# A change to a kernel

A Trainium2 kernel in Tile. Each change is traced through the code before it is run; then its result is given, and at the end why.

## The inputs

The reference program's inputs, by name, type and shape:

~~~text
x: float32 [2, 256, 256]
ctx_1024: float32 [2, 4096, 256]
mask_BxS2_bk0: bool [2, 4096]
mask_BxS2_ik0: int32 [2, 4096]
L0_xattn_Wq: float32 [256, 256]
L0_xattn_bq: float32 [256]
L0_xattn_Wk: float32 [256, 256]
L0_xattn_bk: float32 [256]
L0_xattn_Wv: float32 [256, 256]
L0_xattn_bv: float32 [256]
L0_xattn_Wo: float32 [256, 256]
L0_xattn_bo: float32 [256]
L0_attn_scale1: float32 [256]
L0_attn_scale2: float32 [256]
L0_attn_gamma: float32 [256]
L0_attn_qkv_w: float32 [768, 256]
L0_attn_proj_w: float32 [256, 256]
L0_attn_proj_b: float32 [256]
L0_attn_conv1_w: float32 [512, 256]
L0_attn_conv1_b: float32 [512]
L0_attn_conv2_w: float32 [256, 512]
L0_attn_conv2_b: float32 [256]
L0_ffn_w1_w: float32 [1024, 256]
L0_ffn_w1_s: float32 [1024]
L0_ffn_w2_w: float32 [1024, 256]
L0_ffn_w2_s: float32 [1024]
L0_ffn_h1_w: float32 [1024, 1024]
L0_ffn_h1_s: float32 [1024]
L0_ffn_h2_w: float32 [1024, 1024]
L0_ffn_h2_s: float32 [1024]
L0_ffn_w3_w: float32 [256, 1024]
L0_ffn_w3_s: float32 [256]
L1_xattn_Wq: float32 [256, 256]
L1_xattn_bq: float32 [256]
L1_xattn_Wk: float32 [256, 256]
L1_xattn_bk: float32 [256]
L1_xattn_Wv: float32 [256, 256]
L1_xattn_bv: float32 [256]
L1_attn_Wq: float32 [256, 256]
L1_attn_Wk: float32 [256, 256]
L1_attn_Wv: float32 [256, 256]
L1_attn_gamma: float32 [1]
L1_ffn_gate_w: float32 [8, 256]
L1_ffn_w_gate: float32 [8, 128, 256]
L1_ffn_w_up: float32 [8, 128, 256]
L1_ffn_w_down: float32 [8, 256, 128]
L2_xattn_Wq: float32 [256, 256]
L2_xattn_bq: float32 [256]
L2_xattn_Wk: float32 [256, 256]
L2_xattn_bk: float32 [256]
L2_xattn_Wv: float32 [256, 256]
L2_xattn_bv: float32 [256]
L2_attn_W_k: float32 [256, 256]
L2_attn_W_v: float32 [256, 256]
L2_attn_W_o: float32 [256, 256]
L2_ffn_router_w: float32 [256, 8]
L2_ffn_router_b: float32 [8]
L2_ffn_routed_w1: float32 [8, 256, 128]
L2_ffn_routed_w3: float32 [8, 256, 128]
L2_ffn_routed_w2: float32 [8, 128, 256]
L2_ffn_shared_w1: float32 [2, 256, 128]
L2_ffn_shared_w3: float32 [2, 256, 128]
L2_ffn_shared_w2: float32 [2, 128, 256]
L3_xattn_q_w: float32 [256, 256]
L3_xattn_q_b: float32 [256]
L3_xattn_k_w: float32 [256, 256]
L3_xattn_k_b: float32 [256]
L3_xattn_v_w: float32 [256, 256]
L3_xattn_v_b: float32 [256]
L3_attn_Wq: float32 [256, 256]
L3_attn_Wk: float32 [256, 256]
L3_attn_Wv: float32 [512, 256]
L3_attn_Wg: float32 [512, 256]
L3_attn_Wo: float32 [256, 512]
L3_attn_gnorm_w: float32 [128]
L3_ffn_wq: float32 [256, 256]
L3_ffn_bq: float32 [256]
L3_ffn_wk: float32 [256, 256]
L3_ffn_bk: float32 [256]
L3_ffn_wv: float32 [256, 256]
L3_ffn_bv: float32 [256]
L3_ffn_wo: float32 [256, 256]
L3_ffn_bo: float32 [256]
L3_ffn_ln1_g: float32 [256]
L3_ffn_ln1_b: float32 [256]
L3_ffn_ln2_g: float32 [256]
L3_ffn_ln2_b: float32 [256]
L3_ffn_wr: float32 [256, 8]
L3_ffn_w1: float32 [8, 256, 1024]
L3_ffn_b1: float32 [8, 1024]
L3_ffn_w2: float32 [8, 1024, 256]
L3_ffn_b2: float32 [8, 256]
~~~

## The kernel

This version passes the check below. Parts that the changes do not touch are left out, as marked.

~~~python
from contextlib import ExitStack, contextmanager
import numpy as np
import concourse.bacc as bacc
import concourse.bass as bass
import concourse.tile as tile
from concourse import mybir
from concourse.bass_utils import run_bass_kernel_spmd
F32 = mybir.dt.float32
F32R = mybir.dt.float32r
U8 = mybir.dt.uint8
I32 = mybir.dt.int32
AF = mybir.ActivationFunctionType
ALU = mybir.AluOpType
AX = mybir.AxisListType
PSUM = bass.MemoryType.PSUM
DRAM = bass.MemoryType.DRAM
P = 128
B, S, D, L = 2, 256, 256, 4096
NTOK = B * S
NT = NTOK // P
HEADS, HD = 16, 16
STRIP = 32
GRP = 4
SLOT = 1024
BIG = 1.0e30
def rows128(m):
    r, n = m.shape
    return m.reshape(r // P, P, n).transpose(1, 0, 2)
def half_swapped(w):
    return np.roll(w.reshape(4, 2, 32, -1), 1, axis=1).reshape(w.shape)
def experts(w):
    return w.transpose(1, 0, 2).reshape(w.shape[1], -1)
def _slots():
    s = []
    def slot(*parts):
        s.append(parts)
    def two(name, n, layout):
        for i in range(2):
            slot((f"{name}.{i}", 2, n, lambda a, i=i: layout(a)[:, :, i * n : (i + 1) * n]))
    def deep(name, layout):
        for i in range(2):
            slot((f"{name}.{i}", 4, 256, lambda a, i=i: layout(a)[:, 4 * i : 4 * i + 4]))
# ... lines 43 to 59 left out
    for h in ("h1", "h2"):
        for i in range(8):
            slot((f"f0.{h}.{i}", 8, 128, lambda a, h=h, i=i: rows128(a[f"L0_ffn_{h}_w"].T)[:, :, i * P : (i + 1) * P]))
    deep("f0.w3", lambda a: rows128(a["L0_ffn_w3_w"].T))
    for x, key in (("x1", "L1_xattn"), ("x2", "L2_xattn")):
        slot(
# ... lines 66 to 87 left out
    two("f2.w1", 512, lambda a: rows128(experts(a["L2_ffn_routed_w1"])))
    two("f2.w3", 512, lambda a: rows128(experts(a["L2_ffn_routed_w3"])))
    deep("f2.w2", lambda a: a["L2_ffn_routed_w2"].transpose(1, 0, 2))
    slot(
# ... lines 92 to 115 left out
SLOTS = _slots()
COLS = [
# ... lines 118 to 144 left out
ROWS = [
# ... lines 146 to 148 left out
    ("a0.gamma", 256, "L0_attn_gamma"),
    ("f0.w3", 256, "L0_ffn_w3_s"),
    ("x1.bv", 256, "L1_xattn_bv"),
    ("x2.bv", 256, "L2_xattn_bv"),
# ... lines 153 to 162 left out
def _consts():
    p = np.arange(P)
    eye = np.eye(P, dtype=np.float32)
    tri = (p[:, None] <= p[None, :]).astype(np.float32)
    diag = (p[:, None] // HD == p[None, :] // HD).astype(np.float32)
    slot = np.broadcast_to(p.astype(np.float32), (P, P))
# ... lines 169 to 179 left out
    return [
        ("eye", eye),
        ("first", first),
        ("tri", tri),
# ... lines 184 to 190 left out
def _places(sizes):
    at, places = 0, {}
    for name, n in sizes:
        places[name] = (at, n)
        at += n
    return places, at
COL_AT, NCOL = _places([(n, k) for n, k, _ in COLS])
ROW_AT, NROW = _places([(n, k) for n, k, _ in ROWS])
CONST_AT, NCONST = _places([(n, c.shape[1]) for n, c in _consts()])
def host_arrays(a):
    w = np.zeros((len(SLOTS), P, SLOT), np.float32)
    for i, parts in enumerate(SLOTS):
        at = 0
        for _, r, n, layout in parts:
# ... lines 205 to 207 left out
    for name, k, layout in COLS:
        v = layout(a)
        cols[:, COL_AT[name][0] : COL_AT[name][0] + k] = v.reshape(k, P).T if v.ndim == 1 else v.reshape(P, k)
    ctx = a["ctx_1024"].reshape(B * L, D)
    return {
# ... lines 213 to 219 left out
        "rows": np.concatenate([a[key].reshape(-1) for _, _, key in ROWS])[None, :],
        "consts": np.ascontiguousarray(np.concatenate([c for _, c in _consts()], axis=1)),
    }
class Pair:
    def __init__(self, h, l, both=None):
        self.h, self.l, self.both = h, l, both
    def __getitem__(self, at):
        return Pair(self.h[at], self.l[at])
    def rearrange(self, *a, **k):
        return Pair(self.h.rearrange(*a, **k), self.l.rearrange(*a, **k))
    @property
    def shape(self):
        return self.h.shape
class Lane:
    def __init__(self, top, name, side):
        self.top, self.name, self.side = top, name, side
        self.tc, self.nc, self.ins = top.tc, top.nc, top.ins
        self.sm = top.ctx.enter_context(self.tc.tile_pool(name=f"{name}sm", bufs=2))
        self.n, self.flip = 0, 0
        self.mm_tags, self.mm_turn = ["mm"], 0
        self.score_tags, self.score_turn = [(self, "mm")], 0
    def t(self, pool, shape, tag, dt=F32, **k):
        self.n += 1
        return pool.tile(shape, dt, tag=tag, name=f"{self.name}{tag}_{self.n}", **k)
    def t2(self, pool, shape, tag, **k):
        both = self.t(pool, [shape[0], 2] + list(shape[1:]), tag, F32R, **k)
        return Pair(both[:, 0], both[:, 1], both)
    @contextmanager
    def pool(self, name, **k):
        with self.tc.tile_pool(name=f"{self.name}{name}", side=self.side, **k) as pool:
            yield pool
    def mm(self):
        self.mm_turn = (self.mm_turn + 1) % len(self.mm_tags)
        return self.t(self.ps, [P, 512], self.mm_tags[self.mm_turn])
    def mm2(self):
        return self.mm().rearrange("p (a n) -> p a n", a=2)
    @staticmethod
    def slot(name):
        return next((i, s) for i, s in enumerate(SLOTS) if s[0][0] == name)
    def weights(self, *names, lo=None):
        wraw, wp = self.wraw, self.wp
        i, parts = self.slot(names[0])
        assert tuple(x[0] for x in parts) == names
        used = sum(r * n for _, r, n, _ in parts)
        raw = self.t(wraw, [P, SLOT], "wr")[:, :used]
        self.nc.sync.dma_start(raw, self.ins["w"][i, :, :used])
        w = self.t2(wp, [P, SLOT], "w")[:, :used]
        self.split(w, raw, lo=lo or self.top.w_lo())
        got, at = [], 0
        for _, r, n, _ in parts:
            got.append([w[:, at + k * n : at + (k + 1) * n] for k in range(r)])
            at += r * n
        return got
    def weights_plain(self, name, pool):
        i, ((_, r, n, _),) = self.slot(name)
        raw = self.t(pool, [P, SLOT], "wplain", bufs=6)
        self.nc.sync.dma_start(raw, self.ins["w"][i])
        return raw.rearrange("p (a n) -> p a n", a=r)
    def col(self, name, i=0, n=1):
        at = COL_AT[name][0] + i
        return self.top.cols[:, at : at + n]
    def row(self, name, pool, tag=None):
        at, n = ROW_AT[name]
        r = self.t(pool, [P, n], tag or f"row_{name}", bufs=1)
        self.nc.sync.dma_start(r, self.ins["rows"][0:1, at : at + n].to_broadcast([P, n]))
        return r
    def const(self, pool, name):
        at, n = CONST_AT[name]
        c = self.t(pool, [P, n], f"c_{name}", bufs=1)
        self.nc.sync.dma_start(c, self.ins["consts"][:, at : at + n])
        return c
    def copy(self, out, in_):
        self.flip ^= 1
        if self.flip:
            self.nc.vector.tensor_copy(out, in_)
        else:
            self.nc.scalar.copy(out, in_)
    def split(self, dst, src, bias=None, scale=None, lo=None):
        nc = self.nc
        if scale is not None:
            nc.scalar.activation(dst.h, src, AF.Copy, scale=scale)
            nc.vector.scalar_tensor_tensor(dst.l, src, scale, dst.h, ALU.mult, ALU.subtract)
        elif bias is not None:
            nc.scalar.activation(dst.h, src, AF.Identity, bias=bias)
            nc.vector.scalar_tensor_tensor(dst.l, src, bias, dst.h, ALU.add, ALU.subtract)
        else:
            nc.scalar.copy(dst.h, src)
            if lo is nc.gpsimd:
                lo.tensor_tensor(dst.l, src, dst.h.bitcast(F32), ALU.subtract)
            else:
                nc.vector.tensor_sub(dst.l, src, dst.h)
    def mm3(self, out, a, b, start, stop):
        for i, (x, y) in enumerate(((a.h, b.h), (a.h, b.l), (a.l, b.h))):
            self.nc.tensor.matmul(out, lhsT=x, rhs=y, start=start and i == 0, stop=stop and i == 2)
    def power(self, out, in_):
        self.nc.gpsimd.tensor_tensor(out, in_, self.top.mhalf[:, : in_.shape[1]], ALU.pow)
    def layernorm(self, x, pool, tag="xn", bufs=1, second=None):
        nc = self.nc
        st = self.t(self.sm, [P, 2, 6], "bn_st")
        mv = self.t(self.sm, [P, 2, 2], "bn_mv")
        for i in range(2):
            nc.vector.bn_stats(st[:, i, :], x[:, i, :])
            nc.vector.bn_aggr(mv[:, i, :], st[:, i, :])
        n = 2 if second is None else 4
        ve = self.t(self.sm, [P, n], f"bn_ve{n}")
        if second is not None:
            nc.vector.tensor_scalar(ve[:, 2:], mv[:, :, 1], second[1], second[2], ALU.mult, ALU.add)
        nc.vector.tensor_scalar(ve[:, :2], mv[:, :, 1], 1e-5, None, ALU.add)
        rs = self.t(self.sm, [P, n], f"bn_rs{n}")
        self.power(rs, ve)
        xn = [self.t(pool, [P, 2, D], tag, bufs=bufs)]
        if second is not None:
            xn.insert(0, self.t(pool, [P, 2, D], second[0], bufs=bufs))
        for j, y in enumerate(xn):
            r = rs[:, n - 2 - 2 * j :]
            for i in range(2):
                nc.vector.tensor_scalar(y[:, i, :], x[:, i, :], mv[:, i, 0:1], r[:, i : i + 1], ALU.subtract, ALU.mult)
        return xn[0] if second is None else xn[::-1]
    def transpose2(self, x, c):
        ps = self.mm2()
        for a in range(2):
            for i in range(2):
                self.nc.tensor.transpose(ps[:, a, i * P : (i + 1) * P], x[:, i, (c + a) * P : (c + a + 1) * P], self.top.eye)
        return ps
    def transposed(self, x, pool, tag, n=2, scale=None, bias=None, plain=None, bufs=1):
        nc = self.nc
        xT = self.t2(pool, [P, n, S], tag, bufs=bufs)
        for c in range(0, n, 2):
            ps = self.transpose2(x, c)
            if scale is not None:
                u = self.t(pool, [P, 2, S], tag + "s", bufs=1)
                for a in range(2):
                    if bias is None:
                        nc.vector.tensor_scalar(u[:, a, :], ps[:, a, :], self.col(scale, c + a), None, ALU.mult)
                    else:
                        nc.vector.tensor_scalar(u[:, a, :], ps[:, a, :], self.col(scale, c + a), self.col(bias, c + a), ALU.mult, ALU.add)
                ps = u
            if plain is not None:
                nc.scalar.copy(plain[:, c : c + 2, :], ps)
            self.split(xT[:, c : c + 2, :], ps)
        return xT
    def proj_t(self, w, xT, m, n=2):
        ps = self.mm2()
        for a in range(n):
            for c, wc in enumerate(w):
                self.mm3(ps[:, a, :], wc[:, (m + a) * P : (m + a + 1) * P], xT[:, c, :], c == 0, c == len(w) - 1)
        return ps
    def proj(self, w, xT):
        ps = self.mm2()
        for t in range(2):
            for c, wc in enumerate(w):
                self.mm3(ps[:, t, :], xT[:, c, t * P : (t + 1) * P], wc, c == 0, c == len(w) - 1)
        return ps
    def proj_t_split(self, w, xT, pool, tag, bias=None, scale=None, **k):
        out = self.t2(pool, [P, 2, S], tag, **k)
        ps = self.proj_t(w, xT, 0)
        if bias is None:
            self.split(out, ps, scale=scale)
        else:
            for m in range(2):
                self.split(out[:, m, :], ps[:, m, :], self.col(bias, m))
        return out
    @staticmethod
    def pair(r):
        return r.unsqueeze(1).to_broadcast([P, 2, r.shape[1]])
    def add_rows(self, x, row, pool, tag="xb"):
        xb = self.t(pool, [P, 2, D], tag, bufs=1)
        self.nc.gpsimd.tensor_tensor(xb, x, self.pair(row), ALU.add)
        return xb
    def dram(self, shape, name):
        return self.t(self.top.dram, shape, name)
    ADD = 3 * HD
    def to_dram(self, pair, dst):
        self.nc.sync.dma_start(dst.rearrange("r m p n -> p r m n"), pair.both.bitcast(F32))
    def rows_from(self, x, at, n, src, step=1):
        to = x[at : at + step * (n - 1) + 1 : step].bitcast(F32)
        self.nc.sync.dma_start(to, src.bitcast(F32) if src.dtype == F32R else src)
    def stack(self, x, src, heads, parts, at=0, step=1):
        for i, r in enumerate(parts):
            part = src[r].rearrange("m (h d) n -> d (m h) n", d=HD)
            self.rows_from(x, at + i * HD * step, HD, part[:, heads, :], step)
    KEYS, QUERIES = (0, 0, 1), (0, 1, 0)
    def stack_tile(self, pool, tag, n, ones=(), heads=GRP):
        x = self.t(pool, [P, heads, n], tag, F32R, bufs=1)
        self.nc.gpsimd.memset(x.bitcast(F32), 0.0)
        for at, k in ones:
            for j in range(0, heads, GRP):
                self.rows_from(x[:, j : j + GRP, :].rearrange("p j n -> p (j n)"), at, k, self.top.fill_d[:k, : GRP * n])
        return x
    def shift_rows(self, mp, nm, qs, step=1):
        nc, n = self.nc, nm.shape[2]
        both = self.t(self.sm, [P, 2, 2, n], f"sh_both{n}", F32R)
        nc.vector.tensor_copy(both[:, :, 0, :], nm)
        nc.vector.tensor_sub(both[:, :, 1, :], nm, both[:, :, 0, :].bitcast(F32))
        both = both.bitcast(F32)
        def rest(tie=lambda inst: None):
            ps = self.mm()
            for t in range(2):
                tie(nc.tensor.transpose(ps[: 2 * n, t * P : (t + 1) * P], both[:, t, :, :].rearrange("p a j -> p (a j)"), self.top.eye))
            sh = self.t(mp, [2 * n, S], "sh_row", F32R, bufs=1)
            nc.vector.tensor_copy(sh, ps[: 2 * n, :S])
            for q, at in qs:
                self.rows_from(q, at, 2, sh, step)
        return rest
    def mh_scores(self, mp, keys, queries, scale, tie=lambda inst: None, between=lambda: None):
        nc = self.nc
        p = self.t(mp, [P, GRP, S], "p", bufs=self.p_bufs)
        for a in range(0, GRP, 2):
            ps = self.score()
            for j in range(2):
                tie(nc.tensor.matmul(ps[:, j, :], lhsT=keys(a + j), rhs=queries(a + j), start=True, stop=True))
            self.last_exp = nc.scalar.activation(p[:, a : a + 2, :], ps, AF.Exp, scale=scale)
            between()
        return p
    def mh_values(self, p, v, acc, start, stop, after=None, tie=lambda inst: None):
        for j in range(GRP):
            inst = self.nc.tensor.matmul(acc[STRIP * j : STRIP * j + v(j).shape[1], :S], lhsT=v(j), rhs=p[:, j, :], start=start, stop=stop)
            tie(inst)
            if after is not None:
                order = mybir.DependencyInfo(mybir.DependencyClass.Sync, mybir.DependencyReason.DATA)
                self.tc.add_manual_dep(inst.ins, after.ins.name, order, reason="together")
    def score(self):
        self.score_turn = (self.score_turn + 1) % len(self.score_tags)
        lane, tag = self.score_tags[self.score_turn]
        return lane.t(lane.ps, [P, 512], tag).rearrange("p (a n) -> p a n", a=2)
    def mh_finish(self, g, acc, o, full=True):
        nc = self.nc
        self.ot_turn ^= 1
        oT = self.ots[self.ot_turn]
        if full:
            nc.vector.tensor_copy(oT, acc[:, :S])
        else:
            for j in range(GRP):
                nc.vector.tensor_copy(oT[STRIP * j : STRIP * j + HD + 1, :], acc[STRIP * j : STRIP * j + HD + 1, :S])
        def rest(tie=lambda inst: None):
            ps = self.mm()
            for t in range(2):
                tie(nc.tensor.transpose(ps[:, t * P : (t + 1) * P], oT[:, t * P : (t + 1) * P], self.top.eye))
            ps4 = ps[:, :S].rearrange("p (t j r) -> p t j r", t=2, j=4)
            ri = self.t(self.sm, [P, 2, 4], "mh_ri")
            nc.vector.reciprocal(ri, ps4[:, :, :, HD])
            nc.vector.tensor_mul(
                o[:, :, g * 64 : (g + 1) * 64].rearrange("p t (j d) -> p t j d", j=4),
                ps4[:, :, :, :HD],
                ri.unsqueeze(3).to_broadcast([P, 2, 4, HD]),
            )
        return rest
    def mh_tiles(self, mp):
        self.ots = [self.t(mp, [P, S], f"ot{i}", bufs=1) for i in range(2)]
        self.ot_turn = 0
        for x in self.ots:
            self.nc.gpsimd.memset(x, 0.0)
class Perceiver:
    def __init__(self, ctx, tc, ins, out):
        self.ctx, self.tc, self.nc, self.ins, self.out = ctx, tc, tc.nc, ins, out
        pool = lambda name, **k: ctx.enter_context(tc.tile_pool(name=name, **k))
        self.fix = pool("fix", bufs=1)
        self.xs = pool("x", bufs=2)
        self.dram = pool("dram", bufs=1, space=DRAM)
        self.a, self.x = Lane(self, "a", "left"), Lane(self, "x", "right")
        self.w_turn = 0
    def w_lo(self):
        self.w_turn += 1
        return self.nc.gpsimd if self.w_turn % 2 else None
    def new_x(self, b):
        return self.a.t(self.xs, [P, 2, D], f"x{b}")
    UN = 512
    CK = 256
    JOIN = 4
    def x_queries(self, xp, n, x):
        k, nc = self.a, self.nc
        pre, scale = f"x{n}", (1.0 / 16.0, 1.0, 4.0)[n]
        wq, wk = k.weights(f"{pre}.wq", f"{pre}.wk")
        qkT = self.x.t2(xp, [P, 2, S], "qkT", bufs=2)
        qb, fill = (self.x.t(self.x.sm, [P, 2], tag) for tag in ("qb", "fill"))
        with k.pool("xq", bufs=1) as ap:
            xnT = k.transposed(k.layernorm(x, ap), ap, "xnT")
            qf = k.t(ap, [P, 2, S], "qf")
            ps = k.proj_t(wq, xnT, 0)
            for m in range(2):
                nc.scalar.activation(qf[:, m, :], ps[:, m, :], AF.Identity, bias=k.col(f"{pre}.bq", m))
            qT = k.t2(ap, [P, 2, S], "qT")
            k.split(qT, qf)
            k.split(qkT, k.proj_t(wk, qT, 0), scale=scale)
            psb = k.mm()
            for i in range(2):
                for c in range(2):
                    nc.tensor.matmul(psb[:, i : i + 1], lhsT=qf[:, c, i * P : (i + 1) * P], rhs=k.col(f"{pre}.bk", c), start=c == 0, stop=c == 1)
            nc.vector.tensor_scalar(qb, psb[:, :2], scale, None, ALU.mult)
            if n == 0:
                nc.vector.tensor_scalar(fill, qb, -1.0, -1.0e9, ALU.mult, ALU.add)
        return qkT, qb, fill
    def xattn_mean(self, xp, n, b, queries):
        k, nc = self.x, self.nc
        masked = n == 0
        n_u, n_h = L // self.UN, self.UN // self.CK
        qkT, qb, fill = queries
        ctxT = self.ins["ctxT"].rearrange("(c p) n -> p c n", p=P)
        joined = [None, None]
        prep = self.PREP.get((n, b), ())
        if prep:
            w3 = k.weights("x3.wk", "x3.wv")
        for u in range(n_u):
            v = u % self.JOIN
            if v == 0:
                nm = [k.t(k.sm, [P, self.JOIN], f"nm{q}") for q in range(2)]
                su = [k.t(k.sm, [P, self.JOIN], f"su{q}") for q in range(2)]
                ou = [k.t(xp, [P, self.JOIN, D], f"ou{q}", bufs=1) for q in range(2)]
            if masked:
                gone = k.t(xp, [P, self.UN], "gone", U8, bufs=2)
                at = u * self.UN
                nc.sync.dma_start(gone, self.ins["keep"][b : b + 1, at : at + self.UN].to_broadcast([P, self.UN]))
                nc.vector.tensor_scalar(gone, gone, 0.0, None, ALU.is_equal)
            kx, vx = [], []
            for h in range(n_h):
                at = b * L + u * self.UN + h * self.CK
                for got, name in ((kx, "kx"), (vx, "vx")):
                    both = k.t(xp, [P, 2, 2, self.CK], name, F32R, bufs=self.KV_BUFS[name])
                    got.append(Pair(both[:, 0], both[:, 1]))
                    raw = k.t(xp, [P, 2, self.CK], "raw", bufs=self.KV_BUFS["raw"])
                    if name == "kx":
                        nc.sync.dma_start(raw, ctxT[:, :, at : at + self.CK])
                    else:
                        nc.sync.dma_start(raw, self.ins["ctx"][at : at + self.CK, :].rearrange("(k p) d -> p k d", p=P))
                    k.split(got[h], raw, lo=nc.gpsimd if self.POOL[name] else None)
            for q in range(2):
                ps = k.t(k.ps, [P, self.UN], "s")
                for h in range(n_h):
                    for c in range(2):
                        k.mm3(ps[:, h * self.CK : (h + 1) * self.CK], qkT[:, c, q * P : (q + 1) * P], kx[h][:, c, :], c == 0, c == 1)
                if masked:
                    nc.vector.copy_predicated(ps, gone, fill[:, q : q + 1].to_broadcast([P, self.UN]))
                nc.vector.tensor_reduce(nm[q][:, v : v + 1], ps, axis=AX.X, op=ALU.max, negate=True)
                p = k.t(xp, [P, self.UN], "p", bufs=2)
                nc.scalar.activation(p, ps, AF.Exp, bias=nm[q][:, v : v + 1], accum_out=su[q][:, v : v + 1])
                pst = k.mm()
                for t in range(self.UN // P):
                    nc.tensor.transpose(pst[:, t * P : (t + 1) * P], p[:, t * P : (t + 1) * P], self.eye)
                pT = k.t2(xp, [P, self.UN], "pT", bufs=2)
                k.split(pT, pst)
                acc = k.mm()[:, :D]
                for t in range(self.UN // P):
                    k.mm3(acc, pT[:, t * P : (t + 1) * P], vx[t // 2][:, t % 2, :], t == 0, t == self.UN // P - 1)
                nc.scalar.copy(ou[q][:, v, :], acc)
            if u in prep:
                self.prep(xp, b, u, kx, *w3)
            if v == self.JOIN - 1:
                for q in range(2):
                    joined[q] = self.join(xp, q, nm[q], su[q], ou[q], qb, joined[q])
        ps = k.mm2()
        for q in range(2):
            _, total, o = joined[q]
            r = k.t(k.sm, [P, 1], "ur")
            nc.vector.reciprocal(r, total)
            nc.vector.tensor_scalar(o, o, r, None, ALU.mult)
            for c in range(2):
                nc.tensor.transpose(ps[:, c, q * P : (q + 1) * P], o[:, c * P : (c + 1) * P], self.eye)
        oT = k.t2(xp, [P, 2, S], "qA", bufs=1)
        k.split(oT, ps)
        return oT
    def join(self, xp, q, nm, su, ou, qb, more):
        k, nc = self.x, self.nc
        n = self.JOIN
        e = k.t(k.sm, [P, n + 1], f"ue{q}")
        nc.vector.tensor_scalar(e[:, :n], nm, -1.0, qb[:, q : q + 1], ALU.mult, ALU.add)
        if more is not None:
            nc.vector.tensor_scalar(e[:, n : n + 1], more[0], -1.0, None, ALU.mult)
            n += 1
        m = k.t(k.sm, [P, 1], f"um{q}")
        nc.vector.tensor_reduce(m, e[:, :n], axis=AX.X, op=ALU.max, negate=True)
        nc.scalar.activation(e[:, :n], e[:, :n], AF.Exp, bias=m)
        se = k.t(k.sm, [P, n], f"us{q}{n}")
        nc.vector.tensor_mul(se[:, : self.JOIN], su, e[:, : self.JOIN])
        if more is not None:
            nc.vector.tensor_mul(se[:, n - 1 : n], more[1], e[:, n - 1 : n])
        total = k.t(k.sm, [P, 1], f"ut{q}")
        nc.vector.reduce_sum(total, se, axis=AX.X)
        if more is None:
            o = k.t(xp, [P, D], f"o{q}", bufs=1)
            nc.vector.tensor_scalar(o, ou[:, 0, :], e[:, 0:1], None, ALU.mult)
        else:
            o = more[2]
            nc.vector.tensor_scalar(o, o, e[:, n - 1 : n], None, ALU.mult)
            nc.vector.scalar_tensor_tensor(o, ou[:, 0, :], e[:, 0:1], o, ALU.mult, ALU.add)
        for u in range(1, self.JOIN):
            nc.vector.scalar_tensor_tensor(o, ou[:, u, :], e[:, u : u + 1], o, ALU.mult, ALU.add)
        return m, total, o
    def xattn(self, xp, n, b, x, queries):
        k, nc = self.x, self.nc
        pre = f"x{n}"
        oT = self.xattn_mean(xp, n, b, queries)
        y = self.new_x(b)
        if n == 0:
            wv, wo = k.weights("x0.wv", "x0.wo")
            xb = k.add_rows(x, k.row("x0.bo", xp, "bias"), xp, "xn")
            oT = k.proj_t_split(wv, oT, xp, "pT", bias="x0.bv", bufs=2)
            w = wo
        else:
            (w,) = k.weights(f"{pre}.wv")
            xb = k.add_rows(x, k.row(f"{pre}.bv", xp, "bias"), xp, "xn")
        nc.vector.tensor_add(y, k.proj(w, oT), xb)
        return y
    def prep_alone(self, xp, *stage):
        k, nc = self.x, self.nc
        b, units = self.ALONE.get(stage, (0, ()))
        if not units:
            return
        w3 = k.weights("x3.wk", "x3.wv")
        ctxT = self.ins["ctxT"].rearrange("(c p) n -> p c n", p=P)
        for u in units:
            kx = []
            for h in range(self.UN // self.CK):
                at = b * L + u * self.UN + h * self.CK
                both = k.t(xp, [P, 2, 2, self.CK], "kx", F32R, bufs=self.KV_BUFS["kx"])
                kx.append(Pair(both[:, 0], both[:, 1]))
                raw = k.t(xp, [P, 2, self.CK], "raw", bufs=self.KV_BUFS["raw"])
                nc.sync.dma_start(raw, ctxT[:, :, at : at + self.CK])
                k.split(kx[h], raw, lo=nc.gpsimd)
            self.prep(xp, b, u, kx, *w3)
    def prep(self, xp, b, u, kx, wk, wv):
        k, nc = self.x, self.nc
        for m in range(2):
            ps = k.mm()
            for h, x in enumerate(kx):
                for d in range(2):
                    k.mm3(ps[:, h * self.CK : (h + 1) * self.CK], wk[d][:, m * P : (m + 1) * P], x[:, d, :], d == 0, d == 1)
            kk = k.t2(xp, [P, self.UN], "kvk", bufs=1)
            k.split(kk, ps, k.col("x3.bk", m))
            for dst, part in ((self.kh_d, kk.h), (self.kl_d, kk.l)):
                nc.sync.dma_start(dst[b, u, :HD, 8 * m : 8 * m + 8, :].rearrange("d h n -> h d n"), part.bitcast(F32))
        v = k.t(xp, [P, 4, self.UN // P, GRP, HD + 1], "kvv", bufs=1)
        nc.gpsimd.memset(v[:, :, :, :, HD], 1.0)
        for h, x in enumerate(kx):
            ps = k.mm2()
            for t in range(2):
                for d in range(2):
                    k.mm3(ps[:, t, :], x[:, d, t * P : (t + 1) * P], wv[d], d == 0, d == 1)
            for t in range(2):
                k.copy(v[:, :, 2 * h + t, :, :HD], ps[:, t, :].rearrange("p (g j d) -> p g j d", g=4, j=GRP))
        nc.sync.dma_start(self.v_d[b, :, :, u, :].rearrange("g p n -> p g n"), v.rearrange("p g k j r -> p g (k j r)"))
    RMS = 256.0**0.5 + 1e-6
    def rmsnorm_t(self, x, ap, scale):
        k, nc = self.a, self.nc
        ss = k.t(k.sm, [P, 2], "ss")
        xr = k.t(ap, [P, 2, D], "xr")
        for i in range(2):
            nc.scalar.activation(xr[:, i, :], x[:, i, :], AF.Square, accum_out=ss[:, i : i + 1])
        rn = k.t(k.sm, [P, 2], "rn")
        k.power(rn, ss)
        for i in range(2):
            nc.vector.tensor_scalar(xr[:, i, :], x[:, i, :], rn[:, i : i + 1], self.RMS, ALU.mult, ALU.mult)
        return k.transposed(xr, ap, "xrT", scale=scale)
    def l0_attn(self, b, x):
# ... lines 673 to 677 left out
        with k.pool("a0", bufs=1) as ap:
# ... lines 679 to 687 left out
            nc.scalar.activation(sq, k.proj_t(wq, xrT, 0), AF.Square)
            nc.scalar.activation(qT, sq, AF.Exp, scale=-0.5)
            kx = k.t(ap, [P, 2, D], "kx")
            vx = k.t(ap, [P, 2, 2, 2, P], "vx")
            nc.gpsimd.memset(vx[:, :, :, 1, :], 1.0)
            for i in range(2):
                ps = k.mm()
                for c in range(2):
                    k.mm3(ps, xrT[:, c, i * P : (i + 1) * P], wkv[c], c == 0, c == 1)
                sq = k.t(ap, [P, 2, S], "sq", bufs=2)
                nc.scalar.activation(sq[:, 0, :], ps[:, :256], AF.Square)
                nc.scalar.activation(kx[:, i, :], sq[:, 0, :], AF.Exp, scale=-0.5)
                nc.vector.tensor_copy(vx[:, i, :, 0, :], ps[:, 256:].rearrange("p (c n) -> p c n", c=2))
            kv = k.t(ap, [P, 2, 256], "kv")
            ps = k.mm2()
            for c in range(2):
                for t in range(2):
                    nc.tensor.matmul(ps[:, c, :], lhsT=kx[:, t, c * P : (c + 1) * P], rhs=vx[:, t, c, :, :].rearrange("p a n -> p (a n)"), start=t == 0, stop=t == 1)
            nc.vector.tensor_mul(
                kv.rearrange("p c (a n) -> p (c a) n", a=2),
                ps.rearrange("p c (a n) -> p (c a) n", a=2),
                diag.unsqueeze(1).to_broadcast([P, 4, P]),
            )
            o = k.t(ap, [P, 2, D], "sq", bufs=2)
            for i in range(2):
                ps = k.mm()
                for c in range(2):
                    nc.tensor.matmul(ps[:, c * 256 : (c + 1) * 256], lhsT=qT[:, c, i * P : (i + 1) * P], rhs=kv[:, c, :], start=True, stop=True)
                ps5 = ps.rearrange("p (c a h d) -> p c a h d", c=2, a=2, h=8)
                den = k.t(k.sm, [P, 2, 8], "den")
# ... lines 718 to 720 left out
                nc.vector.tensor_mul(
                    o[:, i, :].rearrange("p (c h d) -> p c h d", c=2, h=8),
                    ps5[:, :, 0, :, :],
                    z.unsqueeze(3).to_broadcast([P, 2, 8, HD]),
                )
            oT = k.transposed(o, ap, "oT")
# ... lines 727 to 730 left out
            yrT = self.rmsnorm_t(y, ap, "a0.s2")
            hT = k.t2(ap, [P, 4, S], "hT")
            hf = k.t(ap, [P, 4, S], "vx")
            for m in range(0, 4, 2):
                ps = k.proj_t(conv1, yrT, m)
                for a in range(2):
                    nc.scalar.activation(hf[:, m + a, :], ps[:, a, :], AF.Gelu, bias=k.col("a0.b1", m + a))
            for m in range(0, 4, 2):
                k.split(hT[:, m : m + 2, :], hf[:, m : m + 2, :])
            base = k.t(ap, [P, 2, D], "kx")
            nc.gpsimd.tensor_tensor(base, x, y, ALU.add)
            nc.gpsimd.tensor_tensor(base, base, k.pair(b2), ALU.add)
# ... lines 743 to 747 left out
    def l0_ffn(self, b, x):
# ... lines 749 to 753 left out
        with k.pool("f0", bufs=2) as fp:
            xnT = k.transposed(k.layernorm(x, fp), fp, "xnT")
            h = k.t2(fp, [P, 8, S], "h")
            for m in range(0, 8, 2):
                psg = k.proj_t(w1[m // 4], xnT, m % 4)
# ... lines 759 to 762 left out
                for a in range(2):
                    nc.vector.scalar_tensor_tensor(u[:, a, :], psu[:, a, :], self.w12[:, m + a : m + a + 1], g[:, a, :], ALU.mult, ALU.mult)
                k.split(h[:, m : m + 2, :], u)
            for name in ("h1", "h2"):
                h2 = k.t2(fp, [P, 8, S], "h")
                for f in range(0, 8, 2):
                    ps = k.mm2()
                    u = k.t(fp, [P, 2, S], "u")
                    for a in range(2):
                        (w,) = k.weights(f"f0.{name}.{f + a}")
                        for c, wc in enumerate(w):
                            k.mm3(ps[:, a, :], wc, h[:, c, :], c == 0, c == 7)
                        nc.scalar.activation(u[:, a, :], ps[:, a, :], AF.Gelu, scale=k.col(f"f0.{name}", f + a))
                    k.split(h2[:, f : f + 2, :], u)
                h = h2
            w3 = k.weights("f0.w3.0")[0] + k.weights("f0.w3.1")[0]
            s3 = k.row("f0.w3", fp)
            out = self.new_x(b)
            u = k.t(fp, [P, 2, D], "u")
            nc.vector.tensor_mul(u, k.proj(w3, h), k.pair(s3))
            nc.gpsimd.tensor_tensor(out, u, x, ALU.add)
        return out
    def tanh_half(self, g, ps, m=None):
        nc = self.nc
        if m is None:
            nc.scalar.activation(g, ps, AF.Tanh, scale=0.5)
        else:
            for a in range(2):
                nc.scalar.activation(g[:, a, :], ps[:, a, :], AF.Tanh, scale=self.w1h[:, m + a : m + a + 1])
        nc.vector.scalar_tensor_tensor(g, g, 1.0, ps, ALU.add, ALU.mult)
    def l1_attn(self, b, x):
# ... lines 794 to 796 left out
        with k.pool("a1", bufs=1) as ap:
# ... lines 798 to 801 left out
            gT = k.proj_t_split(wk, xnT, ap, "gT")
            h = k.t2(ap, [P, 2, D], "h")
            k.split(h, k.proj(wv, xnT))
            base = k.t(ap, [P, 2, D], "base")
            nc.gpsimd.tensor_tensor(base, x, xn, ALU.add)
            out = self.new_x(b)
            ps = k.proj([fT[:, c, :] for c in range(2)], gT)
            nm = k.t(k.sm, [P, 2], "nm2")
            nc.vector.tensor_reduce(nm, ps, axis=AX.X, op=ALU.max, negate=True)
            p = k.t(ap, [P, 2, S], "p")
            su = k.t(k.sm, [P, 2], "su2")
            for t in range(2):
                nc.scalar.activation(p[:, t, :], ps[:, t, :], AF.Exp, bias=nm[:, t : t + 1], accum_out=su[:, t : t + 1])
            ri = k.t(k.sm, [P, 2], "ri2")
            nc.vector.reciprocal(ri, su)
            pT = k.transposed(p, ap, "pT")
            pso = k.proj([h[:, s, :] for s in range(2)], pT)
            u = k.t(ap, [P, 2, D], "u")
            for t in range(2):
                nc.vector.tensor_scalar(u[:, t, :], pso[:, t, :], ri[:, t : t + 1], gamma, ALU.mult, ALU.mult)
            nc.gpsimd.tensor_tensor(out, u, base, ALU.add)
        return out
    def logits(self, k, xnT, gate, bias=None, out=None):
        w = k.col(gate, 0, 16).rearrange("p (c e) -> p c e", c=2)
        ps = k.mm()[:, :16].rearrange("p (t e) -> p t e", t=2)
        for i in range(2):
            for c in range(2):
                self.nc.tensor.matmul(ps[:, i, :], lhsT=xnT[:, c, i * P : (i + 1) * P], rhs=w[:, c, :], start=c == 0, stop=c == 1)
        lg = k.t(k.sm, [P, 2, 8], "lg") if out is None else out
        if bias is None:
            self.nc.vector.tensor_copy(lg, ps)
        else:
            self.nc.vector.tensor_add(lg, ps, bias.unsqueeze(1).to_broadcast([P, 2, 8]))
        return lg
    @staticmethod
    def wide(v):
        return v.unsqueeze(2).to_broadcast([P, v.shape[1], 8])
    def first_max(self, v, tag, hot=None):
        k, nc, nt = self.a, self.nc, v.shape[1]
        mx = k.t(k.sm, [P, nt], f"fm{nt}_{tag}")
        nc.vector.reduce_max(mx, v, axis=AX.X)
        at = k.t(k.sm, [P, nt, 8], f"fm{nt}_at")
        nc.vector.tensor_tensor(at, v, self.wide(mx), ALU.is_equal)
        nc.vector.tensor_mul(at, at, self.first.unsqueeze(1).to_broadcast([P, nt, 8]))
        most = k.t(k.sm, [P, nt], f"fm{nt}_most")
        nc.vector.reduce_max(most, at, axis=AX.X)
        if hot is None:
            hot = k.t(k.sm, [P, nt, 8], f"fm{nt}_hot_{tag}")
        nc.vector.tensor_tensor(hot, at, self.wide(most), ALU.is_equal)
        return mx, hot
    def without(self, v, hot):
        k, nt = self.a, v.shape[1]
        out = k.t(k.sm, [P, nt, 8], f"without{nt}")
        self.nc.vector.scalar_tensor_tensor(out, hot, -BIG, v, ALU.mult, ALU.add)
        return out
    def along(self, fp, g):
        k, nc = self.a, self.nc
        ps = k.mm()
        for i in range(2):
            nc.tensor.transpose(ps[0:8, i * P : (i + 1) * P], g[:, i, :], self.eye)
        row = k.t(fp, [8, S], "grow", bufs=1)
        nc.vector.tensor_scalar(row, ps[0:8, :S], 0.5, None, ALU.mult)
# ... lines 864 to 866 left out
        for e in range(0, 8, 4):
            at = slice(e * S, (e + 4) * S)
            nc.sync.dma_start(out[:, e : e + 4, :].rearrange("p e n -> p (e n)"), d[:, at].to_broadcast([P, 4 * S]))
        return out
    def glu(self, fp, h, wg, wu, xT, m, gate=None):
# ... lines 872 to 877 left out
        if gate is None:
            nc.vector.scalar_tensor_tensor(u, psu, 0.5, g, ALU.mult, ALU.mult)
        else:
            nc.gpsimd.tensor_tensor(g, g, gate, ALU.mult)
            nc.vector.tensor_mul(u, psu, g)
        k.split(h, u)
    def experts_weights(self, g, u, d):
        k = self.a
        wg, wu = [None, None], [None, None]
        for i in range(2):
            (wg[i],) = k.weights(f"{g}.{i}")
            (wu[i],) = k.weights(f"{u}.{i}")
        return wg, wu, lambda: k.weights(f"{d}.0")[0] + k.weights(f"{d}.1")[0]
    def l1_ffn(self, b, x):
        k, nc = self.a, self.nc
        wg, wu, wd = self.experts_weights("f1.wg", "f1.wu", "f1.wd")
        with k.pool("f1", bufs=2) as fp:
            xn = k.layernorm(x, fp)
            xf = k.t(fp, [P, 2, S], "xf", bufs=1)
            k.copy(xf, k.transpose2(xn, 0))
            top, hot = self.first_max(self.logits(k, xf, "f1.gate"), "a")
            gates = self.along(fp, hot)
# ... lines 900 to 977 left out
        w1, w3, w2 = self.experts_weights("f2.w1", "f2.w3", "f2.w2")
# ... lines 979 to 1006 left out
    N_C = L // 1024
    RING = 7
    Q_SETS = 3
    LEAD = 1
    WIDE = 12
    STEPS = 17
    LATER = 8
    EARLY = 3
# ... lines 1015 to 1046 left out
    def x3_queries(self, b, x):
        k = self.a
        (wq,) = k.weights("x3.wq")
        with k.pool("x3q", bufs=1) as ap:
            xnT = k.transposed(k.layernorm(x, ap), ap, "xnT")
            k.to_dram(k.proj_t_split(wq, xnT, ap, "qT", bias="x3.bq"), self.q_d[b])
# ... lines 1053 to 1056 left out
        state, out, full, later = {}, {}, [], []
        tie, step, steps = lambda inst: None, 1, iter(())
        def place(at):
            i, c = divmod(at, n_c)
            b, g = divmod(i, GRP)
            return b, g, c, i
        def max_steps(at, k=k):
# ... lines 1064 to 1106 left out
        def finished(rest, b, g):
            rest(tie)
            at = slice(64 * g, 64 * g + 64)
            o = out[b][:, :, at]
            nc.gpsimd.tensor_tensor(o, o, xs[b][:, :, at], ALU.add)
            nc.gpsimd.tensor_tensor(o, o, k.pair(bv[:, at]), ALU.add)
            if g == GRP - 1:
                full.append((b, out[b]))
        def advance(n=1):
            for _ in range(n):
                next(steps, None)
                for x in later[:]:
                    x[0] -= 1
                    if not x[0]:
                        later.remove(x)
                        x[1]()
        ahead = n_c + self.LEAD
        for at in range(self.EARLY):
# ... lines 1125 to 1127 left out
        xp = self.late
        bv = k.row("x3.bv", xp)
        k.mh_tiles(xp)
        for at in range(self.EARLY, n_c):
# ... lines 1132 to 1135 left out
        for at in range(n_c, ahead):
            steps = max_steps(at)
            advance(self.STEPS)
        last = None
        self.tied = None
        for at in range(n):
# ... lines 1142 to 1164 left out
    def tie(self, inst):
        if self.tied is not None:
            order = mybir.DependencyInfo(mybir.DependencyClass.NoSync, mybir.DependencyReason.DATA)
            self.tc.add_manual_dep(inst.ins, self.tied.ins.name, order, reason="in turn")
        self.tied = inst
    @staticmethod
    def a3_weights(k):
        w = k.weights("a3.wq", "a3.wqs") + k.weights("a3.wk", "a3.wks")
        return w + k.weights("a3.wv") + k.weights("a3.wg")
# ... lines 1174 to 1237 left out
    def f3_tiles(self, k, ap):
        nc = self.nc
        v = k.t(ap, [P, 2, HEADS, STRIP], "v")
        nc.gpsimd.memset(v, 0.0)
        nc.gpsimd.memset(v[:, :, :, HD], 1.0)
        qs, ks = (k.t(ap, [P, HEADS, S], tag, F32R) for tag in "qk")
        for x, at, src in ((ks, k.ADD, 2), (qs, k.ADD, 4)):
            to = x[at:].rearrange("p j n -> p (j n)").rearrange("p (a n) -> p a n", a=2).bitcast(F32)
            nc.sync.dma_start(to, self.fill_d[src : src + P - at].unsqueeze(1).to_broadcast([P - at, 2, GRP * 512]))
        k.mh_tiles(ap)
        return qs, ks, v
# ... lines 1249 to 1297 left out
        sm = lambda tag, *n: k.t(pool, [P, NT, *n], tag)
        m = sm("r_m", 2, 8)
        mx, _ = self.first_max(lg, "a", m[:, :, 0, :])
# ... lines 1301 to 1308 left out
        nm = sm("r_nm", 2, 8)
# ... lines 1310 to 1317 left out
        su = sm("r_su")
        nc.vector.reduce_sum(su, pr, axis=AX.X)
# ... lines 1320 to 1324 left out
        nc.vector.reduce_sum(w, pk, axis=AX.X)
        den = sm("r_den")
        nc.vector.reduce_sum(den, w, axis=AX.X)
# ... lines 1328 to 1337 left out
        tri, ones, slot = consts
# ... lines 1339 to 1342 left out
        ps = [[k.mm() for _ in range(2)] for _ in range(2)]
# ... lines 1344 to 1362 left out
        acc = [k.t(k.ps, [P, 512], "acc").rearrange("p (t d) -> p t d", t=2) for _ in range(2)]
# ... lines 1364 to 1398 left out
    PREP = {(2, 1): range(2, 8)}
    ALONE = {(0, 1): (0, range(8)), (2, 1): (1, range(0, 2))}
    KV_BUFS = {"kx": 3, "vx": 3, "raw": 4}
    POOL = {"kx": 1, "vx": 1}
    @contextmanager
    def psum(self, lane, **tags):
        with self.tc.tile_pool(name=f"{lane.name}ps{lane.n}", bufs=1, space=PSUM, side=lane.side) as pool:
            lane.ps = PoolTags(pool, tags)
            yield
    def run(self):
        nc, a, x = self.nc, self.a, self.x
        self.eye = a.const(self.fix, "eye")
# ... lines 1411 to 1428 left out
        def af(n, b):
            for stage in blocks[n]:
                xb[b] = stage(b, xb[b])
            if n == 2:
                self.x3_queries(b, xb[b])
            else:
                xq[b] = self.x_queries(xp, n + 1, xb[b])
# ... lines 1436 to 1483 left out
        with self.psum(a, mm=6, acc=2), a.pool("wraw", bufs=4) as a.wraw, a.pool("w", bufs=7) as a.wp, a.pool("f3m", bufs=1) as pool:
            self.moe(h2, lg, a.t(pool, [P, NT, D], "out"), base, consts, pool)
class PoolTags:
    def __init__(self, pool, bufs):
        self.pool, self.bufs = pool, bufs
    def tile(self, shape, dt, tag, name):
        return self.pool.tile(shape, dt, tag=tag, name=name, bufs=self.bufs[tag])
def kernel(**inputs):
    arrays = host_arrays({k: np.asarray(v) for k, v in inputs.items()})
    nc = bacc.Bacc("TRN2", target_bir_lowering=False, num_devices=1)
    ins = {n: nc.dram_tensor(f"in_{n}", a.shape, mybir.dt.from_np(a.dtype), kind="ExternalInput").ap() for n, a in arrays.items()}
    out = nc.dram_tensor("out", (NTOK, D), F32, kind="ExternalOutput").ap()
    with tile.TileContext(nc, schedule_with_timeline_sim=True) as tc, ExitStack() as ctx:
        Perceiver(ctx, tc, ins, out).run()
    r = run_bass_kernel_spmd(nc, [{f"in_{n}": a for n, a in arrays.items()}], core_ids=[0])
    return r.results[0]["out"].reshape(B, S, D)
~~~

## The check

Each version is built for the chip and then run in the instruction-level simulator with its race detector on. The run must end, and the outputs must be finite and agree with the reference within bounds. A version can fail by a data race, a semaphore race, a deadlock, NaN or inf, wrong values, a read of memory that it has not written, or a refusal by the build. The simulator fills memory that was never written with NaN and refuses most reads of bytes that still belong to an earlier tile. Tile gives a tile its slot at its first write; tiles of one tag take their slots in the order in which the code first writes them, while other ready work may be reordered; a deadlock over slots is found when the kernel is built.

## Change 1, to the kernel above

~~~diff
--- before.py
+++ after.py
@@ -308,9 +308,9 @@
                 lo.tensor_tensor(dst.l, src, dst.h.bitcast(F32), ALU.subtract)
             else:
                 nc.vector.tensor_sub(dst.l, src, dst.h)
-    def mm3(self, out, a, b, start, stop):
+    def mm3(self, out, a, b, start, stop, tie=lambda inst: None):
         for i, (x, y) in enumerate(((a.h, b.h), (a.h, b.l), (a.l, b.h))):
-            self.nc.tensor.matmul(out, lhsT=x, rhs=y, start=start and i == 0, stop=stop and i == 2)
+            tie(self.nc.tensor.matmul(out, lhsT=x, rhs=y, start=start and i == 0, stop=stop and i == 2))
     def power(self, out, in_):
         self.nc.gpsimd.tensor_tensor(out, in_, self.top.mhalf[:, : in_.shape[1]], ALU.pow)
     def layernorm(self, x, pool, tag="xn", bufs=1, second=None):
@@ -469,6 +469,15 @@
         self.ot_turn = 0
         for x in self.ots:
             self.nc.gpsimd.memset(x, 0.0)
+class Turns:
+    def __init__(self, tc):
+        self.tc, self.last = tc, {}
+    def put(self, inst):
+        engine = inst.ins.engine
+        if engine in self.last:
+            order = mybir.DependencyInfo(mybir.DependencyClass.NoSync, mybir.DependencyReason.DATA)
+            self.tc.add_manual_dep(inst.ins, self.last[engine].ins.name, order, reason="in turn")
+        self.last[engine] = inst
 class Perceiver:
     def __init__(self, ctx, tc, ins, out):
         self.ctx, self.tc, self.nc, self.ins, self.out = ctx, tc, tc.nc, ins, out
@@ -485,6 +494,7 @@
         return self.a.t(self.xs, [P, 2, D], f"x{b}")
     UN = 512
     CK = 256
+    TIES = True
     JOIN = 4
     def x_queries(self, xp, n, x):
         k, nc = self.a, self.nc
@@ -519,53 +529,80 @@
         prep = self.PREP.get((n, b), ())
         if prep:
             w3 = k.weights("x3.wk", "x3.wv")
-        for u in range(n_u):
-            v = u % self.JOIN
-            if v == 0:
-                nm = [k.t(k.sm, [P, self.JOIN], f"nm{q}") for q in range(2)]
-                su = [k.t(k.sm, [P, self.JOIN], f"su{q}") for q in range(2)]
-                ou = [k.t(xp, [P, self.JOIN, D], f"ou{q}", bufs=1) for q in range(2)]
+        state, puts = {}, []
+        order = Turns(self.tc) if self.TIES else None
+        tie = order.put if order else lambda inst, *a: inst
+        def load(u):
             if masked:
                 gone = k.t(xp, [P, self.UN], "gone", U8, bufs=2)
                 at = u * self.UN
                 nc.sync.dma_start(gone, self.ins["keep"][b : b + 1, at : at + self.UN].to_broadcast([P, self.UN]))
                 nc.vector.tensor_scalar(gone, gone, 0.0, None, ALU.is_equal)
-            kx, vx = [], []
-            for h in range(n_h):
-                at = b * L + u * self.UN + h * self.CK
-                for got, name in ((kx, "kx"), (vx, "vx")):
+                state["gone", u] = gone
+            for name in ("kx", "vx"):
+                state[name, u] = []
+                for h in range(n_h):
+                    at = b * L + u * self.UN + h * self.CK
                     both = k.t(xp, [P, 2, 2, self.CK], name, F32R, bufs=self.KV_BUFS[name])
-                    got.append(Pair(both[:, 0], both[:, 1]))
                     raw = k.t(xp, [P, 2, self.CK], "raw", bufs=self.KV_BUFS["raw"])
                     if name == "kx":
                         nc.sync.dma_start(raw, ctxT[:, :, at : at + self.CK])
                     else:
                         nc.sync.dma_start(raw, self.ins["ctx"][at : at + self.CK, :].rearrange("(k p) d -> p k d", p=P))
-                    k.split(got[h], raw, lo=nc.gpsimd if self.POOL[name] else None)
-            for q in range(2):
-                ps = k.t(k.ps, [P, self.UN], "s")
-                for h in range(n_h):
-                    for c in range(2):
-                        k.mm3(ps[:, h * self.CK : (h + 1) * self.CK], qkT[:, c, q * P : (q + 1) * P], kx[h][:, c, :], c == 0, c == 1)
-                if masked:
-                    nc.vector.copy_predicated(ps, gone, fill[:, q : q + 1].to_broadcast([P, self.UN]))
-                nc.vector.tensor_reduce(nm[q][:, v : v + 1], ps, axis=AX.X, op=ALU.max, negate=True)
-                p = k.t(xp, [P, self.UN], "p", bufs=2)
-                nc.scalar.activation(p, ps, AF.Exp, bias=nm[q][:, v : v + 1], accum_out=su[q][:, v : v + 1])
-                pst = k.mm()
-                for t in range(self.UN // P):
-                    nc.tensor.transpose(pst[:, t * P : (t + 1) * P], p[:, t * P : (t + 1) * P], self.eye)
-                pT = k.t2(xp, [P, self.UN], "pT", bufs=2)
-                k.split(pT, pst)
-                acc = k.mm()[:, :D]
-                for t in range(self.UN // P):
-                    k.mm3(acc, pT[:, t * P : (t + 1) * P], vx[t // 2][:, t % 2, :], t == 0, t == self.UN // P - 1)
-                nc.scalar.copy(ou[q][:, v, :], acc)
-            if u in prep:
-                self.prep(xp, b, u, kx, *w3)
+                    x = Pair(both[:, 0], both[:, 1])
+                    k.split(x, raw, lo=nc.gpsimd if self.POOL[name] else None)
+                    state[name, u].append(x)
+        def scores(i):
+            u, q = divmod(i, 2)
+            v = u % self.JOIN
+            if q == 0:
+                load(u)
+                if v == 0:
+                    state["sums", u // self.JOIN] = [
+                        [k.t(k.sm, [P, self.JOIN], f"nm{q}") for q in range(2)],
+                        [k.t(k.sm, [P, self.JOIN], f"su{q}") for q in range(2)],
+                        [k.t(xp, [P, self.JOIN, D], f"ou{q}", bufs=1) for q in range(2)],
+                    ]
+            nm, su, _ = state["sums", u // self.JOIN]
+            ps = k.t(k.ps, [P, self.UN], "s")
+            for h in range(n_h):
+                for c in range(2):
+                    k.mm3(ps[:, h * self.CK : (h + 1) * self.CK], qkT[:, c, q * P : (q + 1) * P], state["kx", u][h][:, c, :], c == 0, c == 1, tie)
+            if masked:
+                tie(nc.vector.copy_predicated(ps, state["gone", u], fill[:, q : q + 1].to_broadcast([P, self.UN])))
+            tie(nc.vector.tensor_reduce(nm[q][:, v : v + 1], ps, axis=AX.X, op=ALU.max, negate=True))
+            p = k.t(xp, [P, self.UN], "p", bufs=2)
+            tie(nc.scalar.activation(p, ps, AF.Exp, bias=nm[q][:, v : v + 1], accum_out=su[q][:, v : v + 1]))
+            state["p", i] = p
+            if q == 1 and u in prep:
+                self.prep(xp, b, u, state["kx", u], *w3)
+        def turned(i):
+            p, pst = state.pop(("p", i)), k.mm()
+            for t in range(self.UN // P):
+                tie(nc.tensor.transpose(pst[:, t * P : (t + 1) * P], p[:, t * P : (t + 1) * P], self.eye))
+            pT = k.t2(xp, [P, self.UN], "pT", bufs=2)
+            tie(nc.scalar.copy(pT.h, pst))
+            tie(nc.vector.tensor_sub(pT.l, pst, pT.h))
+            state["pT", i] = pT
+        def values(i):
+            u, q = divmod(i, 2)
+            v = u % self.JOIN
+            nm, su, ou = state["sums", u // self.JOIN]
+            pT, vx = state.pop(("pT", i)), state["vx", u]
+            acc = k.mm()[:, :D]
+            for t in range(self.UN // P):
+                k.mm3(acc, pT[:, t * P : (t + 1) * P], vx[t // 2][:, t % 2, :], t == 0, t == self.UN // P - 1, tie)
+            tie(nc.scalar.copy(ou[q][:, v, :], acc))
             if v == self.JOIN - 1:
-                for q in range(2):
-                    joined[q] = self.join(xp, q, nm[q], su[q], ou[q], qb, joined[q])
+                joined[q] = self.join(xp, q, nm[q], su[q], ou[q], qb, joined[q])
+        n = 2 * n_u
+        for i in range(n + 2):
+            if i < n:
+                scores(i)
+            if 1 <= i <= n:
+                turned(i - 1)
+            if i >= 2:
+                values(i - 2)
         ps = k.mm2()
         for q in range(2):
             _, total, o = joined[q]
~~~

### Trace

1. Hunks in order.
   - `mm3` gains `tie`, applied to each of its three matmuls.
   - New class `Turns` chains instructions per engine with NoSync edges.
   - `TIES = True` is added.
   - `xattn_mean` is split into `load`, `scores`, `turned` and `values`, run as `scores(i)`, `turned(i-1)`, `values(i-2)`. Tags touched: `gone`(2), `kx`(3), `vx`(3), `raw`(4), `p`(2), `pT`(2), `ou0/ou1`(1), `nm*`/`su*`(2), PSUM `s` and the `mm` tags. No shape or buffer count changes.

2. `mm3`. The default `tie=lambda inst: None` leaves other callers alone. The start flag stays on `i == 0` and stop on `i == 2`. The score groups still run one after another per column half: h=0 covers columns 0..255 with c=0,1, then h=1 covers 256..511. Under the Trainium skill's PSUM page a `first_mm` clears bits over the whole bank on the quadrants it writes, so two groups that both use it must not be open at once in one bank and quadrant. The chained PE order finishes h=0 (six matmuls) before h=1 starts. The clear then removes only bits of finished data, and the data stays.

3. Names. In `xattn_mean`, `n = 2 * n_u` rebinds the parameter `n`. Does a later read still need the layer index? `masked = n == 0` and `self.PREP.get((n, b), ())` are evaluated earlier. The nested functions read `masked`, `prep`, `n_h`, `b` and never `n`, and the tail uses only `joined`. The rebinding is harmless. `q` inside the comprehensions has its own scope. `joined[q] = ...` is an item assignment, so the closure needs no nonlocal.

4. Trips. `n_u` = 4096/512 = 8, so n = 16 and i runs 0..17.
   - i=0: `scores(0)`.
   - i=1: `scores(1)`, `turned(0)`.
   - i=2: `load(1)`, `scores(2)`, `turned(1)`, `values(0)`.
   - i=9: `scores(9)`, `turned(8)`, `values(7)`.
   - i=16: `turned(15)`, `values(14)`.
   - i=17: `values(15)`.

   Each index 0..15 is handled exactly once in each function, and every `state.pop` key was set one trip earlier.

5. `vx`, three slots, two tiles per unit. `load(1)` at i=2 writes vx2 (third slot) and vx3, which needs vx0's slot. vx0 is last read by `values(1)`, emitted at i=3, after vx3's write in the code. Is this a cycle?
   - `values(1)` needs pT(1), vx0, vx1, an `mm` slot, and its PE predecessors: `scores(2)`, `turned(1)`, `values(0)`, `scores(3)`, `turned(2)`.
   - `scores(2)` and `scores(3)` need kx2 and kx3 only.
   - The new loop `for name in ("kx", "vx")` places both kx writes ahead of the vx writes, and the vx splits carry no tie.

   Nothing on the path to `values(1)` needs vx3, so ready work passes it and the slot frees. `values(2)`, which needs vx3, follows `values(1)` in the chain.

6. Middle trip u=4, i=8: vx8 takes the slot of vx5, last read by `values(5)` at i=7. vx9 takes that of vx6, last read by `values(7)` at i=9. The path to `values(7)` runs through `scores(9)` and `turned(8)`, which need kx8 and kx9. kx9 replaces kx6, whose last score read is `scores(7)`. The last unit, u=7, is alike: vx15 waits for vx12 until `values(13)` at i=15, which needs no vx15.

7. `raw`, four slots: per unit kx, kx, vx, vx. The raw tile behind vx3 is held until vx3 can be split, that is until `values(1)`. Could that starve a kx load which `values(1)` needs? The next raw writes are those of `load(2)`. Its kx raws take the slots of unit 1's kx raws, already split; only its last vx raw waits on vx3's raw. `values(1)` needs nothing of unit 2. The dependency ends there.

8. `p` and `pT`. p(i) is written while p(i-1) awaits `turned(i-1)`; p(i-2) was last read by `turned(i-2)` one trip before. Two slots suffice. pT(i-1) is written while pT(i-2) awaits `values(i-2)`; pT(i-3) went with `values(i-3)`. Two again suffice. `gone` for unit u displaces that of u-2, last read in `scores(2u-3)`.

9. `ou0/ou1`, one slot each. The tiles of the second group are made at `scores(8)`, while the first group is still being filled by `values(6)` and `values(7)`. A slot is taken at the first write, though, and that is `values(8)` at i=10 for q=0 and `values(9)` at i=11 for q=1. The joins run inside `values(6)` (q=0) and `values(7)` (q=1), at i=8 and 9. The writes in `nc.scalar.copy(ou[q][:, v, :], acc)` thus follow the joins that read the old tiles. The join instructions are untied, and their inputs come from earlier code.

10. `nm`, `su`. The second group's first write is `scores(8)` for q=0, before the first group's join at the end of i=8. Two slots in `sm` hold both generations. At the join for q=0, columns 0..3 come from `scores(0,2,4,6)`; for q=1 from `scores(1,3,5,7)`. Each `values` passes its own group's lists through `state["sums", u // self.JOIN]`.

11. PSUM. `s` is written by `scores(i)` and last read by its own Exp. The pst tile is drained by the copy and subtract of `turned`; acc by the copy in `values`. Each drain is emitted before the next `mm` allocation of the pipeline, so even a small count (the `run` lines are left out) makes no cycle. `prep`, for units 2..7 of (2, 1), now takes its four `mm` tiles in `scores(2u+1)`, needing kx of u and its weights, not vx. It precedes `turned(2u)` in both code and tag order, and its tiles drain in its own body.

12. Ties. Each edge runs from an instruction to an earlier one on the same engine, in code order, so the ties alone are acyclic. Cross-engine data (Exp to transpose, copy to subtract, subtract to `mm3`) still goes through tile tracking. On VectorE `copy_predicated` and `tensor_reduce` share `ps` and are tied NoSync. The skill's VectorE page says same-engine read-after-write needs a wait. The tie records an additional edge; the tracked read-after-write on `ps` remains Tile's to order, and no printed line removes it.

13. Operands. `nc.vector.tensor_sub(pT.l, pst, pT.h)` has one PSUM input, legal under the skill's PSUM page, and matches the body of the former `split`. `inst.ins` is used by the existing `tie`; only `.engine` is new as an attribute.

14. Weighing. No stale or unwritten read appears, and the arithmetic is unchanged. The riskiest new access is vx3 (generally vx(2u+1)) reusing a slot whose last reader comes later in the code. It is closed by the untied vx splits, which keep `values(2u-1)` independent of that write. The remaining doubt is the builder's handling of the ties. The forecast is that the version should pass.

Verdict before the run: it passes the check (chance of passing: 86 in 100).

### Result

The version passed the check.

## Why change 1 passed

A near version deadlocked:

~~~text
DeadlockException: Deadlock detected!
Tile xkvv_1165_10034 (needed by I-10035, InstMemset from kernel.py::688) is waiting for a slot of tag 'kvv' of pool 'xx' (bufs=1); all of that tag's slots are held by xkvv_1129_9849.
Tile xw_1277_10753 (needed by I-10754, InstTensorCopy from kernel.py::306) is waiting for a slot of tag 'w' of pool 'xw' (bufs=2); all of that tag's slots are held by xw_1050_9456, xw_1272_10730.
Tile xkx_1109_9722 (needed by I-9725, InstTensorCopy from kernel.py::306) is waiting for a slot of tag 'kx' of pool 'xx' (bufs=3); all of that tag's slots are held by xkx_1089_9621, xkx_1091_9626, xkx_1107_9717.
[cut]
~~~

From that version to this one:

~~~diff
--- before.py
+++ after.py
@@ -575,4 +575,6 @@
             tie(nc.scalar.activation(p, ps, AF.Exp, bias=nm[q][:, v : v + 1], accum_out=su[q][:, v : v + 1]))
             state["p", i] = p
+            if q == 1 and u in prep:
+                self.prep(xp, b, u, state["kx", u], *w3)
         def turned(i):
             p, pst = state.pop(("p", i)), k.mm()
@@ -592,6 +594,4 @@
                 k.mm3(acc, pT[:, t * P : (t + 1) * P], vx[t // 2][:, t % 2, :], t == 0, t == self.UN // P - 1, tie)
             tie(nc.scalar.copy(ou[q][:, v, :], acc))
-            if q == 1 and u in prep:
-                self.prep(xp, b, u, state["kx", u], *w3)
             if v == self.JOIN - 1:
                 joined[q] = self.join(xp, q, nm[q], su[q], ou[q], qb, joined[q])
~~~

The easiest break was when `prep` frees the `kx` tiles. Each unit writes two, and `KV_BUFS` gives three slots, so unit u+1's second `kx` tile needs a slot of unit u. `prep(u)` reads those tiles.

The near version called `prep` in `values(2u+1)`, at trip 2u+3. Then `load(u+1)`, `scores(2u+2)` and `turned(2u+2)` precede it. `prep`'s `k.mm()` tiles follow the pst of `turned(2u+2)` in tag order; that pst needs `scores(2u+2)`, which needs both `kx` tiles of u+1, and the second waits for `prep(u)`: a cycle.

The message fits. Counting tile names, `xkx_1089_9621` and `xkx_1091_9626` are unit 2, `xkx_1107_9717` is unit 3's first tile, the waiting `xkx_1109_9722` its second, and `xkvv_1129_9849` belongs to `prep` of unit 2. The later `kvv` and `w` waits are likely followers.

Here `if q == 1 and u in prep:` stands in `scores`, at trip 2u+1, before `load(u+1)` and `turned(2u)`. Every `kx` reader of unit u thus precedes the next unit's loads. The deciding rule is the check's: tiles of one tag are first written in code order.

On a chip. No chip run of this version is shown, and a pass in the simulator leaves that open.

The trace in hindsight. Step 11 decided it: `prep` "precedes `turned(2u)` in both code and tag order". That is the property the near version lacked. 

The trace ranked the `vx` reuse highest and never counted `kx`'s three slots against `prep`'s reads; step 6 took only the "last score read" of kx6, though `prep(3)` reads it too in (2, 1). So the real danger was closed through `mm` order alone.

Step 11's "even a small count" argued for any number of `mm` slots, so it did not need the left-out `run` lines. The pass settles, for the checker, step 14's doubt about ties and the slot questions of steps 5 to 9.

To carry over. When a loop is software-pipelined in Tile, find every reader of a short-slotted tile, side work such as `prep` included, and check that none depends, through the order of another tag, on the next unit's tile that waits for that slot.
